# A change to a kernel

A Trainium2 kernel in Tile. Each change is traced through the code before it is run; then its result is given, and at the end why.

## The inputs

From the reference program:

~~~python
kernel_name = 'mk_conv_preact_d2_conv_nchw48_42d280'
~~~

The reference program's inputs, by name, type and shape:

~~~text
x: float32 [1, 48, 256, 256]
L0_conv_w_qkv: float32 [144, 48]
L0_conv_w_dw: float32 [144, 1, 3, 3]
L0_conv_temperature: float32 [8, 1, 1]
L0_conv_w_proj: float32 [48, 48]
L1_conv_Ws: float32 [3, 64, 64]
L1_conv_Hs: float32 [3, 64, 64]
L1_conv_Cs: float32 [3, 48, 48]
~~~

## The kernel

This version passes the check below. Parts that the changes do not touch are left out, as marked.

~~~python
import math
from contextlib import ExitStack
import concourse.bass as bass
import concourse.tile as tile
from concourse import mybir
from concourse._compat import with_exitstack
from concourse.masks import make_identity
F32 = mybir.dt.float32
F32R = mybir.dt.float32r
AF = mybir.ActivationFunctionType
ALU = mybir.AluOpType
AX = mybir.AxisListType
PSUM = bass.MemoryType.PSUM
DRAM = bass.MemoryType.DRAM
C = 48
H = W = 256
HALF = H // 2
P2 = 2 * C
SP3 = 4
PF = 128
KS = 4
KK = KS * KS
NH = 8
HD = C * KK // NH
NT = (H // KS) * (W // KS)
NBORDER = (H // KS + 2) * (W // KS + 2) - NT
EPS = 1e-5
TMAX = 60.0
CH = 7
CR = 9
HC = 3 * C // NH
NP1 = CH * HC
NZ = NP1 // 3
PX = W // KS
H0 = 2
M0 = H0 * HC
M1 = (NH - H0) * HC
GROUPS = [(0, H0), (H0, NH)]
NOT = 2
SR = 4
# ... lines 41 to 46 stand in the diff
    tc: tile.TileContext,
    x: bass.AP,
    w_qkvT: bass.AP,
    w_dw: bass.AP,
    temp: bass.AP,
    w_projT: bass.AP,
# ... lines 53 to 56 left out
    hmat: bass.AP,
    chead: bass.AP,
    out: bass.AP,
):
    nc = tc.nc
    xc = x.rearrange("b c y x -> (b c) y x")
# ... lines 63 to 72 stand in the diff
    make_identity(nc, ident)
    plain = const.tile([128, 2], F32, name="plain")
    nc.vector.memset(plain[:, 0:1], 0.0)
    nc.vector.memset(plain[:, 1:2], 1.0)
    ones = const.tile([1, 1], F32, name="ones")
    nc.vector.memset(ones, 1.0)
    tb = const.tile([1, NH], F32, name="tb")
    nc.gpsimd.dma_start(out=tb, in_=temp.rearrange("h a b -> (a b) h"))
    rows_of = [[slice(s * 64 + k, (s + 1) * 64, SP3) for k in range(3)] for s in range(2)]
    plain = const.tile([128, 2], F32, name="plain")
    nc.vector.memset(plain[:, 0:1], 0.0)
    nc.vector.memset(plain[:, 1:2], 1.0)
    gm = const.tile([PF, PF], F32, name="gm")
    wq = const.tile([PF, 64], F32, name="wq")
    nc.vector.memset(wq, 0.0)
# ... lines 88 to 96 stand in the diff
        twice = ini.tile([C, 64 + C], F32, name="twice")
        nc.vector.memset(twice, 0.0)
        w48 = ini.tile([C, 3 * C], F32, name="w48")
        nc.gpsimd.dma_start(out=w48, in_=w_qkvT)
        g48 = ini.tile([C, C], F32, name="g48")
        nc.gpsimd.dma_start(out=g48, in_=gmat[0:C, 0:C])
        p48 = ini.tile([C, C], F32, name="p48")
        nc.gpsimd.dma_start(out=p48, in_=w_projT)
        unit = ident[:C, :C].rearrange("c (i k) -> c i k", k=3)
        for s in range(2):
# ... lines 107 to 109 left out
            nc.vector.tensor_copy(twice[:, s * 64 : s * 64 + C], ident[:C, :C])
        nc.vector.tensor_add(spread, one_half[:, 0], one_half[:, 1])
        def through(lhsT, rhs, more=()):
            ps = ips.tile([128, 512], F32, name="ips")
            ps = ps[: lhsT.shape[1], : rhs.shape[1]]
            pairs = [(lhsT, rhs), *more]
            for i, (a, b) in enumerate(pairs):
                nc.tensor.matmul(ps, lhsT=a, rhs=b, start=(i == 0), stop=(i + 1 == len(pairs)))
            return ps
        def by_head(w, h0, h1):
            return w.rearrange("p (z h e) -> p z h e", z=3, h=NH)[:, :, h0:h1]
        def mixed(w, n):
            return w[:, : n * HC].rearrange("p (h z e) -> p z h e", h=n, z=3)
        ps = through(spread, w48)
        nc.vector.tensor_copy(mixed(wq, H0), by_head(ps, 0, H0))
        ps = through(twice, w48)
        nc.vector.tensor_copy(mixed(wr, NH - H0), by_head(ps, H0, NH))
        nc.vector.tensor_copy(fold, through(one_half[:, 0], twice))
        gs = ini.tile([C, PF], F32, name="gs")
        nc.vector.tensor_copy(gs, through(g48, spread))
        nc.vector.tensor_copy(gm, through(spread, gs))
        wt = ini.tile([C, 2, P2], F32, name="wt")
        nc.vector.memset(wt, 0.0)
        ps = ips.tile([128, 512], F32, name="ips")
        nc.tensor.transpose(ps[:C, :C], p48, ident[:C, :C])
# ... lines 135 to 140 stand in the diff
            src = plain[:, int(value) : int(value) + 1].rearrange("p (u v) -> p u v", u=1)
            eng.copy(t, src.to_broadcast([128, a, b]))
# ... lines 143 to 156 stand in the diff
    rstd0 = const.tile([PF, 1], F32, name="rstd0")
# ... lines 158 to 167 stand in the diff
        pm = pspool.tile([PF, 1], F32, name="pm", tag="pstat")
        nc.tensor.matmul(pm, lhsT=gm, rhs=mv[:, 0:1], start=True, stop=True)
        behind()
        nc.vector.tensor_copy(mean, pm)
        d = pool.tile([PF, 1], F32, name="gsd")
        nc.vector.tensor_sub(d, mv[:, 0:1], mean)
        e = pool.tile([PF, 1], F32, name="gse")
        nc.vector.scalar_tensor_tensor(e, d, d, mv[:, 1:2], ALU.mult, ALU.add)
        pv = pspool.tile([PF, 1], F32, name="pv", tag="pstat")
        nc.tensor.matmul(pv, lhsT=gm, rhs=e, start=True, stop=True)
        behind()
# ... lines 179 to 181 left out
        nc.scalar.activation(g, f, AF.Sqrt)
        nc.vector.reciprocal(rstd, g)
    def both_halves(t, y, n):
        return [t[:, s * HALF + y : s * HALF + y + n, :] for s in range(2)]
    def begin(to, rows, engs, into=True):
        for k in range(3):
            for s in range(2):
                a, b = (to[rows_of[s][k]], rows[s][k::3])
                engs[s % len(engs)].dma_start(out=a if into else b, in_=b if into else a)
    order = [(3, 0), (3, 1), (2, 0), (2, 1), (1, 1), (1, 0), (0, 1), (0, 0)]
    def both_parts(t, k, y, n):
        yw, i = order[k]
        y += yw * WS + i * TP // PX * KS
        return [t[:, y + s * (WS // 2) : y + s * (WS // 2) + n, :] for s in range(2)]
    class Strip:
        def __init__(self, j):
            self.j = j
        def load(self):
            self.xs = cv.tile([64 + C, SR, W], F32, name="xs", bufs=2)
            for s, rows in enumerate(both_halves(xc, SR * self.j, SR)):
                nc.sync.dma_start(out=self.xs[s * 64 : s * 64 + C], in_=rows)
        def run(self, pool):
            self.ot = ots[self.j % len(ots)]
            for i in range(0, SR, 2):
                ps = pool.tile([128, 2, 512], F32, name="big")
                for s in range(2):
                    r = slice(s * 64, s * 64 + C)
                    nc.tensor.matmul(
                        ps[:M1, s, :],
# ... lines 211 to 215 left out
                nc.scalar.activation(
                    self.ot[:, :, i : i + 2, 1 : W + 1],
                    ps[:M1].rearrange("p s (a b) -> p s a b", a=2),
                    AF.Identity,
                    bias=bias[:M1, 1:2],
                )
        def store(self):
# ... lines 223 to 255 stand in the diff
                self.acc,
                self.pad[:, dy : dy + KS, dx : dx + W],
                dwt[:, self.h, tap : tap + 1],
                self.acc,
                ALU.mult,
# ... lines 261 to 267 stand in the diff
            nc.vector.tensor_reduce(self.ss, self.sq.rearrange("p a (x b) -> p x a b", b=KS), AX.XY, ALU.add)
# ... lines 269 to 284 stand in the diff
            z = self.pool.tile([NP1, PX], F32, name="z", bufs=self.bufs)
            nc.vector.tensor_mul(z, y, y)
            nc.vector.tensor_mul(z, z, n)
            nc.vector.scalar_tensor_tensor(z, z, -10.0 / 3.0, z, ALU.add, ALU.mult)
            nc.vector.scalar_tensor_tensor(y, z, 5.0, y, ALU.add, ALU.mult)
            nc.vector.tensor_mul(z, y, y)
            nc.vector.scalar_tensor_tensor(z, z, -0.5 * 0.375**2, n, ALU.mult, ALU.mult)
            nc.vector.scalar_tensor_tensor(y, z, 1.5, y, ALU.add, ALU.mult)
            nc.vector.tensor_scalar(y, y, nmul3[:, self.h : self.h + 1], nadd, ALU.mult, ALU.add)
            self.y = y
        def scale(self):
            acc = self.acc.rearrange("p a (x b) -> p a x b", b=KS)
            y = self.y.rearrange("p (u x v) -> p u x v", u=1, v=1).to_broadcast([NP1, KS, PX, KS])
            nc.vector.tensor_tensor(acc, acc, y, ALU.mult)
        def patches(self):
            self.o = self.pool.tile([NP1, KK, PX], F32, name="o", bufs=self.bufs)
            nc.scalar.copy(
                self.o.rearrange("p (a b) x -> p a b x", a=KS), self.acc.rearrange("p a (x b) -> p a b x", b=KS)
            )
        def high(self):
            self.oh = self.pool.tile([NP1, KK, PX], F32R, name="oh", bufs=self.bufs)
            nc.scalar.copy(self.oh, self.o)
        def low(self, eng=nc.vector):
            self.ol = self.pool.tile([NP1, KK, PX], F32R, name="ol", tag="t4", bufs=self.bufs)
            eng.tensor_sub(self.ol, self.o, self.oh.bitcast(F32))
        def store(self, parts=(0, 1, 2), eng=nc.gpsimd):
            px = slice(self.r * PX, (self.r + 1) * PX)
            for i in parts:
                p = slice(2 * NZ, NP1) if i == 2 else slice(0, 2 * NZ)
                eng.dma_start(
                    out=qkv[self.h][i].rearrange("z j (c k) n -> (z j c) k n", k=KK)[p, :, px],
                    in_=(self.o if i == 2 else (self.ol if i else self.oh).bitcast(F32))[p],
                )
# ... lines 318 to 346 stand in the diff
                nc.tensor.matmul(
                    ps[:, i, :],
                    lhsT=qt[:, r, q0 : q0 + 128],
                    rhs=kts[2 * j + i][:, r // 2, :],
                    start=(r == 0),
                    stop=(r == 2),
                )
    def depthwise_all(h):
        rows = [Depthwise(h, r) for r in range(CR + 1)]
        rows[0].load()
        for i, d in enumerate(rows):
            if i < CR:
                rows[i + 1].load()
            d.first()
            for t in range(1, 9):
# ... lines 362 to 408 stand in the diff
            for y in (0, H + 1):
                nc.gpsimd.dma_start(out=t[:, y, :], in_=zr[: (h1 - h0) * HC])
        xr = xnp.tile([PF, HALF, W], F32, name="xr")
        parts = [8, 24, 32, 32, 16, 8, 4, 4]
        st0 = cst.tile([PF, HALF * W // 512, 6], F32, name="st0")
        for i, LR in enumerate(parts):
            j = sum(parts[:i])
            fill(xr[:, j : j + LR, :], nc.vector if i in (0, 2) else nc.scalar)
            begin(xr[:, j : j + LR, :], both_halves(xc, j, LR), (nc.sync, nc.scalar))
        for j in range(0, HALF, 16):
            for i in range(0, 16, 2):
                nc.vector.bn_stats(st0[:, (j + i) // 2, :], xr[:, j + i : j + i + 2, :].rearrange("p a b -> p (a b)"))
        group_stats(st0, mean0, rstd0, cst, nps)
        for g, w in enumerate((wq, wr)):
            if g:
                both = cst.tile([64 + C, 2], F32, name="both")
                pf = nps.tile([64 + C, 2], F32, name="pf", tag="pstat")
# ... lines 426 to 429 left out
            m = w.shape[1]
            pb = nps.tile([128, 1], F32, name="pb0", tag="pstat")
            if g:
                nc.tensor.matmul(pb[:m], lhsT=w[:C], rhs=both[:C, 0:1], start=True, stop=True)
            for o in (0, 64) if g == 0 else ():
# ... lines 435 to 483 stand in the diff
                        y = c * QR + n * OR + i
                        nc.tensor.matmul(
                            ps[c * 64 : (c + 1) * 64, s, :],
                            lhsT=wq[r],
                            rhs=xr[r, y : y + 2, :].rearrange("p a b -> p (a b)"),
                            start=True,
# ... lines 490 to 496 stand in the diff
            for c in range(2):
# ... lines 498 to 503 stand in the diff
    NX = 3
    one = attention.enter_context(tc.tile_pool(name="one", bufs=2, space=PSUM))
    ots = [cv.tile([M1, 2, SR, W + 2], F32, name=f"ot{i}") for i in range(NOT)]
    def edges():
        for t in ots:
            nc.gpsimd.memset(t[:, :, :, 0:1], 0.0)
            nc.gpsimd.memset(t[:, :, :, W + 1 : W + 2], 0.0)
    with tc.If(nc.values_load(large) > 0):
        edges()
        with tc.tile_pool(name="sps", bufs=2, space=PSUM) as sps:
            for j in range(HALF // SR):
                w = Strip(j)
# ... lines 516 to 522 stand in the diff
        ) as mps:
            for h in range(NH):
                kts = []
                for m in range(NM):
                    kt = mk.tile([128, 2, 512], F32R, name="mkt")
                    load_keys(kt, h, m)
                    kts.append(kt)
                for nb in range(NB):
# ... lines 531 to 534 left out
                    for j in range(4):
                        ps = mps.tile([128, 2, 512], F32, name="mps")
                        logits(ps, qt, kts, nb % 2 * 128, j)
                        cut = mq.tile([128, 1024], F32, name="cut")
                        nc.vector.tensor_scalar(
                            cut, ps.rearrange("p a b -> p (a b)"), 1.0, 0.0, ALU.mult, ALU.max, accum_out=mx[:, j : j + 1]
                        )
# ... lines 542 to 549 stand in the diff
        NK = 4
        NS = 3
        LOADS = (1, 2, 4, 5, 7, 8)
        RP = TP // PX * KS
        NG = NB // G
        keys, queries, values, oaccs = {}, {}, {}, {}
        def load_key(h, m, eng=nc.sync):
            keys[h, m] = ah.tile([128, 2, 512], F32R, name="kt", bufs=14)
            load_keys(keys[h, m], h, m, eng)
        def load_query(h, g):
            queries[h, g] = ah.tile([128, 3, 256], F32R, name="qt", bufs=2)
# ... lines 561 to 567 stand in the diff
            for i in range(4):
                nc.tensor.transpose(ps[:, i, :], values[h, m][:, i * 128 : (i + 1) * 128], ident[:HD, :HD])
            vT = ah.tile([128, 4, HD], F32, name="vT", bufs=8)
            nc.scalar.copy(vT, ps)
            values[h, m] = vT
        border = ao.tile([128, 1], F32, name="border")
        nc.vector.memset(border, math.log(NBORDER))
        def scores(h, *nbs, behind=None):
            blocks = []
            for nb in nbs:
# ... lines 578 to 581 left out
                blocks.append((h, nb, e, zs))
            kts = [keys[h, m] for m in range(NM)]
            for j in range(4):
                for h, nb, e, zs in blocks:
                    b = h * NB + nb
                    ps = big.tile([128, 2, 512], F32, name="big")
                    logits(ps, queries[h, nb // 2], kts, nb % 2 * 128, j)
                    nc.scalar.activation(
                        e[:, j * 1024 : (j + 1) * 1024],
                        ps.rearrange("p a b -> p (a b)"),
# ... lines 592 to 595 left out
                if j == 0 and behind:
                    behind()
            return blocks
        def normalised(h, nb, e, zs):
            zt = asm.tile([128, 1], F32, name="zt")
            nc.vector.tensor_reduce(zt, zs, AX.X, ALU.add)
            rz = asm.tile([128, 1], F32, name="rz")
            nc.vector.reciprocal(rz, zt)
            vn = asm.tile([128, HD], F32, name="vn")
            nc.vector.tensor_scalar_mul(vn, values[h, nb // 4][:, nb % 4, :], rz)
            return e, vn
        def parts_of(slot):
            q, j = divmod(slot, NS)
            return q * (NS + 1) + j, q * (NS + 1) + NS, j
        def weigh(h, g, blocks, pair):
            ps = big.tile([128, 2, 512], F32, name="big")
            for u in range(2):
                m, last, j = parts_of(2 * pair + u)
                for i, (e, vn) in enumerate(blocks):
                    for p in range(NS + 1):
                        c, n = (p, m) if p < NS else (j, last)
                        nc.tensor.matmul(
                            ps[p * 32 : (p + 1) * 32, u, :],
# ... lines 619 to 623 left out
            if g == 0:
                oaccs[h, pair] = ao.tile([128, 2, 512], F32, name="oacc", bufs=4)
                nc.vector.tensor_copy(oaccs[h, pair], ps)
                return
            old = oaccs[h, pair]
            if h == NH - 1 and g == NG - 1 and pair == 2:
                oaccs[h, pair] = pe.tile([128, 2, 512], F32, name="last")
            nc.vector.tensor_add(oaccs[h, pair], ps, old)
        def store(h, pair):
            T = 512 // TP
# ... lines 634 to 639 stand in the diff
                    eng.dma_start(
                        out=rows.rearrange("t c n -> c t n"),
                        in_=oaccs[h, pair][p0:p1, u, :].rearrange("c (t n) -> c t n", t=T),
                    )
        def load_pot0(ki, half, c0, c1, eng):
            w, i = order[0]
            src = os_[(w * 2 + i) * 2 + half].rearrange("(c k) n -> c k n", k=KK)
            r = half * C
            eng.dma_start(out=pot0[ki][r + c0 : r + c1], in_=src[c0:c1, ki * KS : (ki + 1) * KS, :])
# ... lines 649 to 654 left out
        strips = [Strip(j) for j in range(HALF // SR)]
        with tc.manual_schedule():
            load_query(0, 1)
            strips[0].load()
            block, other = scores(0, 0, 1)
            for h in range(NH):
                more = h + 1 < NH
                rows = {r: Depthwise(h + 1, r) for r in range(CR + 1)} if more else {}
                for g in range(NG):
                    p, d, n = rows.get(g - 2), rows.get(g - 1), rows.get(g)
                    if not more and g == 0:
                        convolution.close()
                        early = ExitStack()
                        pe = early.enter_context(tc.tile_pool(name="pe", bufs=1, side="right"))
                        xts = [pe.tile([PF, RP, W], F32, name=f"xt{t}") for t in range(NX)]
                        for t in xts:
                            nc.gpsimd.memset(t, 1.0)
                        pot0 = [ah.tile([128, 2, 512], F32R, name="kt", bufs=14) for _ in range(KS)]
# ... lines 673 to 675 left out
                    if more and CR + 2 <= g < CR + 6:
                        for m in range(2 if g < CR + 5 else 1):
                            load_value(h + 1, (g - CR - 2) * 2 + m)
                    if h > 0 and g == 1:
                        load_value(h, NM - 1)
                    if more and CR + 3 <= g < CR + 6:
                        for m in range(2):
                            load_key(h + 1, (g - CR - 3) * 2 + m)
                    blocks = [normalised(*block)]
                    if h or g:
                        (other,) = scores(h, g * G + 1, behind=p and p.norm)
                    if p:
                        p.root()
# ... lines 689 to 693 left out
                    elif more:
                        load_query(h + 1, g + 2 - NG)
                    if p:
                        p.scale()
                    if d:
                        for t in range(1, 4):
                            d.tap(t)
# ... lines 701 to 755 left out
        def project(k, pot, part, xt, new):
            R = xt.shape[1]
            PY = R // KS
            xv = xt.rearrange("p (py ki) x -> p ki py x", ki=KS)
            for ki in range(KS):
                ps = new(PY)
# ... lines 762 to 774 left out
        def in_big(n):
            ps = big.tile([128, 2, 512], F32, name="big")
# ... lines 777 to 783 left out
    HW = WS // 2
    PR = 8
    NPC = HW // PR
    CF = 64
    units = [(yw, xh) for yw in range(H // WS) for xh in range(2)]
# ... lines 789 to 791 left out
    def load_piece(yw, i, s, y, n, eng):
        y0 = yw * WS + s * HW + i * PR + y
        for k in range(3):
            eng.dma_start(out=piece(yw, i)[rows_of[s][k], y : y + n, :], in_=x1s[k::3, y0 : y0 + n, :])
    with tc.tile_pool(name="pjx", bufs=1) as pjx, tc.tile_pool(name="pj", bufs=1) as pj, tc.tile_pool(name="pjs", bufs=1) as pjs, tc.tile_pool(
        name="pps", bufs=3, space=PSUM
    ) as pps, tc.tile_pool(name="pp1", bufs=1, space=PSUM) as pp1:
# ... lines 799 to 811 left out
        at = pjs.tile([64, PF], F32, name="at")
# ... lines 813 to 819 left out
        for k, xus_k in enumerate(xus, 1):
            yw, i = order[k]
            ot = pots[k % 3]
# ... lines 823 to 841 left out
        with tc.manual_schedule(engines={mybir.EngineType.PE}):
# ... lines 843 to 856 left out
    with tc.tile_pool(name="lz", bufs=2) as lz, tc.tile_pool(name="lr", bufs=6) as lr, tc.tile_pool(name="ly", bufs=2) as ly, tc.tile_pool(name="ps1", bufs=2, space=PSUM) as ps1, tc.tile_pool(
        name="ps2", bufs=1, space=PSUM
    ) as ps2, tc.tile_pool(name="ps3", bufs=1, space=PSUM) as ps3:
# ... lines 860 to 895 left out
        def over_c(u):
# ... lines 897 to 899 left out
            for p in range(NPC):
                xq = piece(yw, p)
                for g, (y0, n) in enumerate(((0, 3), (3, 3), (6, 2))):
# ... lines 903 to 914 left out
                    to, src = zv[:, :, y : y + n, :], pa[:, :, : n * T3 * C].rearrange("p s (y k) -> p s y k", y=n)
                    copy = nc.scalar.copy if (p * 3 + g) % (4 if u else 2) == 1 else nc.vector.tensor_copy
# ... lines 917 to 953 left out
        def residual(u, q, pc):
# ... lines 955 to 957 left out
            rv = rt[:, :, cols].rearrange("p (s i) x -> p s i x", s=2)
# ... lines 959 to 966 left out
        with tc.manual_schedule():
# ... lines 968 to 973 left out
            late = None
            for u in range(NU):
                yw, xh = units[u]
                ahead = over_c(u + 1) if u + 1 < NU else iter(())
                for q in range(NQ):
# ... lines 979 to 989 left out
                    late = u, q
            over_h(*late)
def kernel(**inputs):
# ... lines 993 to 996 left out
    half = _np.arange(P2) // C
# ... lines 998 to 1017 left out
    for name, a in given:
        a = _np.ascontiguousarray(a)
        arrays[f"in_{name}_dram"] = a
        args.append(nc.dram_tensor(f"in_{name}_dram", a.shape, mybir.dt.from_np(a.dtype), kind="ExternalInput").ap())
    args.append(nc.dram_tensor("out_0_dram", (1, C, H, W), F32, kind="ExternalOutput").ap())
# ... lines 1023 to 1026 left out
~~~

## The check

Each version is built for the chip and then run in the instruction-level simulator with its race detector on. The run must end, and the outputs must be finite and agree with the reference within bounds. A version can fail by a data race, a semaphore race, a deadlock, NaN or inf, wrong values, a read of memory that it has not written, or a refusal by the build. The simulator fills memory that was never written with NaN and refuses most reads of bytes that still belong to an earlier tile. Tile gives a tile its slot at its first write; tiles of one tag take their slots in the order in which the code first writes them, while other ready work may be reordered; a deadlock over slots is found when the kernel is built.

## Change 1, to the kernel above

~~~diff
--- before.py
+++ after.py
@@ -41,6 +41,12 @@
 TP = 256
 T3 = 3
 WS = 64
+HE = HC // 3
+BR = 16
+BQ = 4
+QR = HALF // 2
+BI = (BR + 2) * HE
+BN = 4 * PX
 @with_exitstack
 def conv_preact_kernel(
     ctx: ExitStack,
@@ -63,10 +69,11 @@
     oc = out.rearrange("b c y x -> (b c) y x")
     const = ctx.enter_context(tc.tile_pool(name="const", bufs=1))
     dram = ctx.enter_context(tc.tile_pool(name="dram", bufs=1, space=DRAM))
-    TR = 2 * CR * KS + (CH - 1) * CR * KS
+    TR = H + BR * BQ + 2
     CN = CR * PX
     t1 = [dram.tile([(h1 - h0) * HC, TR, W + 2], F32, name=f"t1_{h0}") for h0, h1 in GROUPS]
-    qkv = [dram.tile([3, 3, CH, HD, CN + PX], F32, name=f"qkv{h}") for h in range(NH)]
+    qkv = [None] + [dram.tile([3, 3, CH, HD, CN + PX], F32, name=f"qkv{h}") for h in range(1, NH)]
+    qkv0 = dram.tile([3, 3, 4, HD, BQ, BN], F32, name="qkv0")
     os_ = dram.tile([NT // TP, C * KK, TP], F32, name="os_")
     x1s = dram.tile([C, H, W], F32, name="x1s")
     ident = const.tile([128, 128], F32, name="ident")
@@ -88,9 +95,17 @@
     wr = const.tile([64 + C, M1], F32, name="wr")
     wp = const.tile([P2, PF], F32, name="wp")
     spread = const.tile([C, PF], F32, name="spread")
+    same = const.tile([NP1, NP1], F32, name="same")
+    nmul = const.tile([NP1, NH], F32, name="nmul")
+    nadd = const.tile([NP1, 1], F32, name="nadd")
+    nmul3 = const.tile([NP1, NH], F32, name="nmul3")
     taps = ExitStack()
     early_only = taps.enter_context(tc.tile_pool(name="diag", bufs=1))
     fold = early_only.tile([PF, 64 + C], F32, name="fold")
+    band = early_only.tile([BI, 3, 3, HD], F32, name="band")
+    same4 = early_only.tile([HD, HD], F32, name="same4")
+    temp0 = early_only.tile([HD, 1], F32, name="temp0")
+    dws = w_dw.rearrange("(z h e) i a b -> z e h (i a b)", z=3, h=NH)
     with tc.tile_pool(name="ini", bufs=1, side="right") as ini, tc.tile_pool(name="ips", bufs=2, space=PSUM) as ips:
         one_half = ini.tile([C, 2, PF], F32, name="half")
         nc.vector.memset(one_half, 0.0)
@@ -135,6 +150,75 @@
         for s in range(2):
             nc.vector.tensor_copy(wt[:, s, s * C : (s + 1) * C], ps[:C, :C])
         nc.vector.tensor_copy(wp, through(wt[:, 0], one_half[:, 0], [(wt[:, 1], one_half[:, 1])]))
+        w27 = ini.tile([HE, 3, 9], F32, name="w27")
+        for z in range(3):
+            nc.gpsimd.dma_start(out=w27[:, z, :], in_=dws[z][:, 0, :])
+        pick6 = ini.tile([HE, BR + 2, HE], F32, name="pick6")
+        nc.vector.tensor_copy(
+            pick6, ident[:HE, :HE].rearrange("k (u c) -> k u c", u=1).to_broadcast([HE, BR + 2, HE])
+        )
+        dwk = ini.tile([BI, 3, 3, 3], F32, name="dwk")
+        nc.vector.tensor_copy(
+            dwk.rearrange("p z a b -> p (z a b)"),
+            through(pick6.rearrange("k y c -> k (y c)"), w27.rearrange("c z t -> c (z t)")),
+        )
+        moved = ini.tile([BI, 3, HD], F32, name="moved")
+        for dy in range(3):
+            nc.vector.tensor_copy(
+                moved[:, dy, :].rearrange("p (l c k) -> p l c k", l=4, c=HE),
+                ident[:BI, dy * HE : dy * HE + HD].rearrange("p (l k c) -> p l c k", l=4, c=HE),
+            )
+        for z in range(3):
+            for dx in range(3):
+                to = band[:, z, dx, :]
+                for dy in range(3):
+                    at = moved[:, dy, :]
+                    if dy == 0:
+                        nc.vector.tensor_scalar_mul(to, at, dwk[:, z, dy, dx : dx + 1])
+                    else:
+                        nc.vector.scalar_tensor_tensor(to, at, dwk[:, z, dy, dx : dx + 1], to, ALU.mult, ALU.add)
+        pick4 = ini.tile([4, 4, HD // 4], F32, name="pick4")
+        nc.vector.tensor_copy(
+            pick4, ident[:4, :4].rearrange("k (l u) -> k l u", u=1).to_broadcast([4, 4, HD // 4])
+        )
+        pick4 = pick4.rearrange("k l u -> k (l u)")
+        nc.vector.tensor_copy(same4, through(pick4, pick4))
+        tabs = const.tile([1, 2], F32, name="tabs")
+        nc.vector.tensor_reduce(tabs[:, 0:1], tb, AX.X, ALU.max)
+        nc.vector.tensor_reduce(tabs[:, 1:2], tb, AX.X, ALU.min, negate=True)
+        tlarge = const.tile([1, 1], F32, name="tlarge")
+        nc.vector.tensor_reduce(tlarge, tabs, AX.X, ALU.max)
+        large = const.tile([1, 1], mybir.dt.int32, name="large")
+        nc.vector.tensor_single_scalar(large, tlarge, TMAX, ALU.is_gt)
+        pick = ini.tile([2 * CH, NP1], F32, name="pick")
+        nc.vector.memset(pick, 0.0)
+        nc.vector.tensor_copy(
+            pick.rearrange("k (z j c) -> k z j c", j=CH, z=3)[:, 0:2],
+            ident[: 2 * CH, : 2 * CH]
+            .rearrange("k (z j u) -> k z j u", j=CH, u=1)
+            .to_broadcast([2 * CH, 2, CH, 6]),
+        )
+        pk = ips.tile([128, 512], F32, name="ips")[:NP1, :NP1]
+        nc.tensor.matmul(pk, lhsT=pick, rhs=pick, start=True, stop=True)
+        nc.vector.tensor_copy(same, pk)
+        row = ini.tile([1, NH + 1, NP1], F32, name="row")
+        rv = row.rearrange("u i (z j c) -> u i z j c", j=CH, z=3)
+        nc.vector.memset(row, 0.0)
+        for i in range(NH):
+            nc.vector.tensor_copy(
+                rv[:, i, 0], tb[:, i : i + 1].rearrange("u (j c) -> u j c", j=1).to_broadcast([1, CH, 6])
+            )
+        nc.vector.memset(rv[:, :NH, 1], 1.0)
+        nc.vector.memset(rv[:, NH, 2], 1.0)
+        pr = ips.tile([128, 512], F32, name="ips")[:NP1, : NH + 1]
+        for i in range(NH + 1):
+            nc.tensor.matmul(pr[:, i : i + 1], lhsT=row[:, i, :], rhs=ones, start=True, stop=True)
+        nc.vector.tensor_copy(nmul, pr[:, :NH])
+        nc.vector.tensor_copy(nadd, pr[:, NH : NH + 1])
+        nc.vector.tensor_scalar_mul(nmul3, nmul, 0.375)
+        one4 = ini.tile([1, HD], F32, name="one4")
+        nc.vector.memset(one4, 1.0)
+        nc.vector.tensor_copy(temp0, through(one4, tb[:, 0:1]))
     def fill(t, eng, value=0.0):
         if eng is nc.scalar:
             _, a, b = t.shape
@@ -143,14 +227,10 @@
         else:
             eng.memset(t, value)
     dwt = const.tile([NP1, NH, 9], F32, name="dwt")
-    dws = w_dw.rearrange("(z h e) i a b -> z e h (i a b)", z=3, h=NH)
     for z in range(3):
         for j in range(CH):
             p = (z * CH + j) * 6
             nc.gpsimd.dma_start(out=dwt[p : p + 6], in_=dws[z])
-    diag = early_only.tile([NP1, 9, NP1], F32, name="diag")
-    for t in range(9):
-        nc.gpsimd.tensor_scalar_mul(diag[:, t, :], ident[:NP1, :NP1], dwt[:, 0, t : t + 1])
     nmx = const.tile([128, NH * NT // 128], F32, name="nmx")
     nc.vector.memset(nmx, 0.0)
     mean0 = const.tile([PF, 1], F32, name="mean0")
@@ -158,10 +238,6 @@
     mean1 = const.tile([PF, 1], F32, name="mean1")
     rstd1 = const.tile([PF, 1], F32, name="rstd1")
     bias = const.tile([128, 2], F32, name="bias")
-    same = const.tile([NP1, NP1], F32, name="same")
-    nmul = const.tile([NP1, NH], F32, name="nmul")
-    nadd = const.tile([NP1, 1], F32, name="nadd")
-    nmul3 = const.tile([NP1, NH], F32, name="nmul3")
     def group_stats(st, mean, rstd, pool, pspool, behind=lambda: None):
         mv = pool.tile([PF, 2], F32, name="mv")
         nc.vector.bn_aggr(mv, st.rearrange("p n s -> p (n s)"))
@@ -223,33 +299,20 @@
             for s, rows in enumerate(both_halves(t1[1][:, 1:, :], SR * self.j, SR)):
                 nc.sync.dma_start(out=rows, in_=self.ot[:, s])
     class Depthwise:
-        def __init__(self, h, r, pool=None):
+        def __init__(self, h, r):
             self.h, self.r = h, r
-            self.pool, self.bufs = (pool, 4) if pool else (cv, 1)
-        def load(self, engs=(nc.sync,)):
+            self.pool, self.bufs = cv, 1
+        def load(self):
             g = [i for i, (h0, h1) in enumerate(GROUPS) if h0 <= self.h < h1][0]
             c0 = (self.h - GROUPS[g][0]) * HC
             self.pad = self.pool.tile([NP1, KS + 2, W + 2], F32, name="pad", bufs=2 * self.bufs)
             rows = t1[g][c0 : c0 + HC, self.r * KS : self.r * KS + CH * CR * KS, :]
             rows = rows.rearrange("(z c) (j y) x -> z j c y x", z=3, j=CH)[:, :, :, : KS + 2, :]
             for z in range(3):
-                engs[z % len(engs)].dma_start(out=self.pad[z * NZ : (z + 1) * NZ], in_=rows[z])
+                nc.sync.dma_start(out=self.pad[z * NZ : (z + 1) * NZ], in_=rows[z])
         def first(self):
             self.acc = self.pool.tile([NP1, KS, W], F32, name="acc", bufs=2)
             nc.scalar.mul(self.acc, self.pad[:, 0:KS, 0:W], dwt[:, self.h, 0:1])
-        def taps_on_tensor(self, diag, ps):
-            for i in range(2):
-                for tap in range(9):
-                    dy, dx = divmod(tap, 3)
-                    y = dy + 2 * i
-                    nc.tensor.matmul(
-                        ps[:, i, :],
-                        lhsT=diag[:, tap, :],
-                        rhs=self.pad[:, y : y + 2, dx : dx + W],
-                        start=(tap == 0),
-                        stop=(tap == 8),
-                    )
-            self.acc = ps.rearrange("p i (a x) -> p (i a) x", a=2)
         def tap(self, tap):
             dy, dx = divmod(tap, 3)
             nc.vector.scalar_tensor_tensor(
@@ -261,7 +324,7 @@
                 ALU.add,
             )
         def square(self):
-            self.sq = self.pool.tile([NP1, KS, W], F32, name="sq", tag="t4" if self.bufs == 1 else "sq", bufs=self.bufs)
+            self.sq = self.pool.tile([NP1, KS, W], F32, name="sq", tag="t4", bufs=self.bufs)
             nc.scalar.activation(self.sq, self.acc, AF.Square)
         def reduce(self):
             self.ss = self.pool.tile([NP1, PX], F32, name="ss", bufs=self.bufs)
@@ -269,16 +332,10 @@
         def norm(self):
             self.pn = one.tile([NP1, PX], F32, name="pn", tag="one")
             nc.tensor.matmul(self.pn, lhsT=same, rhs=self.ss, start=True, stop=True)
-        def root(self, on_scalar=False):
+        def root(self):
             n = self.pool.tile([NP1, PX], F32, name="n", bufs=2)
             nc.vector.tensor_scalar_max(n, self.pn, 1e-24)
             y = self.pool.tile([NP1, PX], F32, name="y", bufs=2)
-            if on_scalar:
-                nc.scalar.activation(n, n, AF.Sqrt)
-                nc.vector.reciprocal(y, n)
-                nc.vector.tensor_scalar(y, y, nmul[:, self.h : self.h + 1], nadd, ALU.mult, ALU.add)
-                self.y = y
-                return
             nc.vector.tensor_scalar(
                 y.bitcast(mybir.dt.int32), n.bitcast(mybir.dt.int32), -0.5, 1597463007.0, ALU.mult, ALU.add
             )
@@ -318,29 +375,33 @@
     NB = NT // 128
     G = 2
     NM = NT // 512
-    def load(to, src, n0, n1, eng=nc.sync):
+    def load(to, h, i, z, n0, n1, eng=nc.sync, r0=0, r1=HD):
+        if h == 0:
+            b, n = divmod(n0, KS * BN)
+            src = qkv0[i, z].rearrange("l r b n -> b r l n")[b, r0:r1, n // BN : (n + n1 - n0) // BN, :]
+            eng.dma_start(out=to.rearrange("p (l n) -> p l n", n=BN), in_=src)
+            return
+        src = qkv[h][i, z]
         n = n0
         while n < n1:
             j = min(n // CN, CH - 1)
             m = min(n1, (j + 1) * CN if j < CH - 1 else NT)
-            eng.dma_start(out=to[:, n - n0 : m - n0], in_=src[j, :, n - j * CN : m - j * CN])
+            eng.dma_start(out=to[:, n - n0 : m - n0], in_=src[j, r0:r1, n - j * CN : m - j * CN])
             n = m
     def load_keys(kt, h, m, eng=nc.sync):
         col = m * 512, (m + 1) * 512
-        k0, k1 = (qkv[h][i, 1] for i in range(2))
         to = kt.bitcast(F32)
-        load(to[0:HD, 0, :], k0, *col, eng)
-        load(to[HD:128, 0, :], k1[:, 0:32], *col, eng)
-        load(to[0:64, 1, :], k1[:, 32:], *col, eng)
-        load(to[64:128, 1, :], k1[:, 32:], *col, eng)
+        load(to[0:HD, 0, :], h, 0, 1, *col, eng)
+        load(to[HD:128, 0, :], h, 1, 1, *col, eng, 0, 32)
+        load(to[0:64, 1, :], h, 1, 1, *col, eng, 32)
+        load(to[64:128, 1, :], h, 1, 1, *col, eng, 32)
     def load_queries(qt, h, g):
         col = g * 256, (g + 1) * 256
         to = qt.bitcast(F32)
         for i in range(2):
-            qi = qkv[h][i, 0]
-            load(to[0:HD, i, :], qi, *col)
-            load(to[HD:128, i, :], qi[:, 0:32], *col)
-            load(to[i * 64 : (i + 1) * 64, 2, :], qi[:, 32:], *col)
+            load(to[0:HD, i, :], h, i, 0, *col)
+            load(to[HD:128, i, :], h, i, 0, *col, nc.sync, 0, 32)
+            load(to[i * 64 : (i + 1) * 64, 2, :], h, i, 0, *col, nc.sync, 32)
     def logits(ps, qt, kts, q0, j):
         for i in range(2):
             for r in range(3):
@@ -362,47 +423,73 @@
                 d.tap(t)
             for f in (d.square, d.reduce, d.norm, d.root, d.scale, d.patches, d.high, d.low, d.store):
                 f()
-    def depthwise_first():
-        with tc.tile_pool(name="dg", bufs=1) as dg, tc.tile_pool(name="dps", bufs=3, space=PSUM) as dps:
-            rows = [Depthwise(0, r, dg) for r in range(CR + 1)]
-            on_tensor = [r for r in range(CR + 1) if r % 2 == 0 or r == CR]
-            def on_row(r):
-                if r in on_tensor:
-                    rows[r].taps_on_tensor(diag, dps.tile([NP1, 2, 512], F32, name="dps"))
-                else:
-                    rows[r].first()
-                    for t in range(1, 9):
-                        rows[r].tap(t)
-            for d in rows[:2]:
-                d.load((nc.sync, nc.scalar))
-            for d in rows[2:6]:
-                d.load()
-            with tc.manual_schedule(engines={mybir.EngineType.PE}):
-                on_row(0)
-                for i in range(0, CR + 1, 2):
-                    if i + 1 not in on_tensor:
-                        on_row(i + 1)
-                    on_row(min(i + 2, CR))
-                    for d in rows[i + 6 : i + 8]:
-                        d.load()
-                    for d in rows[i : i + 2]:
-                        late = d.r >= CR - 1
-                        d.square()
-                        d.reduce()
-                        d.norm()
-                        d.root(on_scalar=True)
-                        d.scale()
-                        d.patches()
-                        d.high()
-                        d.store((0,), nc.sync)
-                        d.low(nc.vector if late else nc.gpsimd)
-                        d.store((1,), nc.sync if late else nc.gpsimd)
-                        d.store((2,), nc.gpsimd if late else nc.sync)
+    class Banded:
+        def __init__(self, b, z, pad, spare):
+            self.b, self.z, self.pad, self.spare = b, z, pad, spare
+        def load(self):
+            rows = t1[0][self.z * HE : (self.z + 1) * HE]
+            for q in range(4):
+                y = q * QR + self.b * BR
+                nc.sync.dma_start(
+                    out=self.pad[0 : BR * HE, q, :], in_=rows[:, y : y + BR, :].rearrange("c y x -> y c x")
+                )
+            for y in range(BR, BR + 2):
+                y0 = self.b * BR + y
+                src = rows[:, y0 : y0 + H, :].rearrange("c (q y) x -> c q y x", q=4)[:, :, 0, :]
+                nc.sync.dma_start(out=self.pad[y * HE : (y + 1) * HE], in_=src)
+        def taps(self, pool, half):
+            if half == 0:
+                self.ps = pool.tile([HD, 2, 512], F32, name="bps")
+            to = self.ps[:, half, :].rearrange("p (q k x) -> p q x k", q=2, k=KS)
+            for dx in range(3):
+                nc.tensor.matmul(
+                    to,
+                    lhsT=band[:, self.z, dx, :],
+                    rhs=self.pad[:, half * 2 : half * 2 + 2, dx : dx + W].rearrange("p q (x k) -> p q x k", k=KS),
+                    start=(dx == 0),
+                    stop=(dx == 2),
+                )
+            self.acc = self.ps.rearrange("p i (q k x) -> p (i q) k x", q=2, k=KS)
+        def square(self):
+            self.sq = self.spare["sq"]
+            nc.scalar.activation(
+                self.sq.rearrange("p q n -> p (q n)"), self.ps.rearrange("p i n -> p (i n)"), AF.Square
+            )
+        def reduce(self):
+            self.ss = small.tile([HD, 4, PX], F32, name="ss4")
+            nc.vector.tensor_reduce(self.ss, self.sq.rearrange("p q (k x) -> p q x k", k=KS), AX.X, ALU.add)
+        def norm(self, pool):
+            self.pn = pool.tile([HD, BN], F32, name="pn4")
+            nc.tensor.matmul(self.pn, lhsT=same4, rhs=self.ss.rearrange("p q x -> p (q x)"), start=True, stop=True)
+        def root(self):
+            n = small.tile([HD, BN], F32, name="n4")
+            nc.vector.tensor_scalar_max(n, self.pn, 1e-24)
+            nc.scalar.activation(n, n, AF.Sqrt)
+            self.y = small.tile([HD, BN], F32, name="y4")
+            nc.vector.reciprocal(self.y, n)
+            if self.z == 0:
+                nc.vector.tensor_scalar_mul(self.y, self.y, temp0)
+        def scale(self):
+            self.o = self.spare["o"]
+            y = self.y.rearrange("p (q u x) -> p q u x", q=4, u=1).to_broadcast([HD, 4, KS, PX])
+            nc.vector.tensor_tensor(self.o.rearrange("p k (q x) -> p q k x", q=4), self.acc, y, ALU.mult)
+        def copy(self):
+            self.o = self.spare["o"]
+            nc.scalar.copy(self.o.rearrange("p k (q x) -> p q k x", q=4), self.acc)
+        def high(self):
+            self.oh = self.spare["oh"].bitcast(F32R)
+            nc.scalar.copy(self.oh, self.o)
+        def low(self):
+            self.ol = self.spare["ol"].bitcast(F32R)
+            nc.vector.tensor_sub(self.ol, self.o, self.oh.bitcast(F32))
+        def store(self, i, eng):
+            o = (self.o if i == 2 else (self.ol if i else self.oh).bitcast(F32))
+            eng.dma_start(out=qkv0[i, self.z].rearrange("l (a k) b n -> b (l a) k n", k=KS)[self.b], in_=o)
     with tc.tile_pool(name="xn", bufs=1) as xnp, tc.tile_pool(name="cst", bufs=1) as cst, tc.tile_pool(
         name="oip", bufs=1
-    ) as oip, tc.tile_pool(
-        name="nps", bufs=2, space=PSUM
-    ) as nps, tc.tile_pool(name="pw", bufs=3, space=PSUM) as pw:
+    ) as oip, tc.tile_pool(name="small", bufs=2) as small, tc.tile_pool(
+        name="nps", bufs=1, space=PSUM
+    ) as nps, tc.tile_pool(name="pw", bufs=1, space=PSUM) as pw, tc.tile_pool(name="pu", bufs=2, space=PSUM) as pu:
         zr = cst.tile([128, W + 2], F32, name="zr")
         nc.gpsimd.memset(zr, 0.0)
         for (h0, h1), t in zip(GROUPS, t1):
@@ -435,49 +522,19 @@
                 nc.tensor.matmul(pb[o : o + m], lhsT=w[:64], rhs=mean0[:64], start=True, stop=True)
             m = 128 if g == 0 else m
             nc.vector.tensor_scalar_mul(bias[:m, g : g + 1], pb[:m], -1.0)
-        tabs = const.tile([1, 2], F32, name="tabs")
-        nc.vector.tensor_reduce(tabs[:, 0:1], tb, AX.X, ALU.max)
-        nc.vector.tensor_reduce(tabs[:, 1:2], tb, AX.X, ALU.min, negate=True)
-        tlarge = const.tile([1, 1], F32, name="tlarge")
-        nc.vector.tensor_reduce(tlarge, tabs, AX.X, ALU.max)
-        large = const.tile([1, 1], mybir.dt.int32, name="large")
-        nc.vector.tensor_single_scalar(large, tlarge, TMAX, ALU.is_gt)
-        pick = cst.tile([2 * CH, NP1], F32, name="pick")
-        nc.vector.memset(pick, 0.0)
-        nc.vector.tensor_copy(
-            pick.rearrange("k (z j c) -> k z j c", j=CH, z=3)[:, 0:2],
-            ident[: 2 * CH, : 2 * CH]
-            .rearrange("k (z j u) -> k z j u", j=CH, u=1)
-            .to_broadcast([2 * CH, 2, CH, 6]),
-        )
-        pk = nps.tile([NP1, NP1], F32, name="pk", tag="pstat")
-        nc.tensor.matmul(pk, lhsT=pick, rhs=pick, start=True, stop=True)
-        nc.vector.tensor_copy(same, pk)
-        row = cst.tile([1, NH + 1, NP1], F32, name="row")
-        rv = row.rearrange("u i (z j c) -> u i z j c", j=CH, z=3)
-        nc.vector.memset(row, 0.0)
-        for i in range(NH):
-            nc.vector.tensor_copy(
-                rv[:, i, 0], tb[:, i : i + 1].rearrange("u (j c) -> u j c", j=1).to_broadcast([1, CH, 6])
-            )
-        nc.vector.memset(rv[:, :NH, 1], 1.0)
-        nc.vector.memset(rv[:, NH, 2], 1.0)
-        pr = nps.tile([NP1, NH + 1], F32, name="pr", tag="pstat")
-        for i in range(NH + 1):
-            nc.tensor.matmul(pr[:, i : i + 1], lhsT=row[:, i, :], rhs=ones, start=True, stop=True)
-        nc.vector.tensor_copy(nmul, pr[:, :NH])
-        nc.vector.tensor_copy(nadd, pr[:, NH : NH + 1])
-        nc.vector.tensor_scalar_mul(nmul3, nmul, 0.375)
         OR = 4
-        QR = HALF // 2
-        ois = [oip.tile([128, 2, OR, W + 2], F32, name=f"oi{i}") for i in range(5)]
+        NQ1 = QR // OR
+        ois = [oip.tile([128, 2, OR, W + 2], F32, name=f"oi{i}") for i in range(4)]
         for t in ois:
             nc.gpsimd.memset(t[:, :, :, 0:1], 0.0)
             nc.gpsimd.memset(t[:, :, :, W + 1 : W + 2], 0.0)
-        for n in range(QR // OR):
-            ot = ois[n % len(ois)]
+        done = []
+        def mix(n):
+            ot = ois[len(done) % len(ois)]
+            first = len(done) < AHEAD
             for i in range(0, OR, 2):
-                ps = pw.tile([128, 2, 512], F32, name="pw")
+                of = pu if first and (len(done) * 2 + i // 2) % 3 else pw
+                ps = of.tile([128, 2, 512], F32, name="pw", tag="bps" if of is pu else "pw")
                 for c in range(2):
                     for s in range(2):
                         r = slice(s * 64, (s + 1) * 64)
@@ -490,7 +547,7 @@
                             stop=True,
                         )
                 dst, src = ot[:, :, i : i + 2, 1 : W + 1], ps.rearrange("p s (a b) -> p s a b", a=2)
-                if i:
+                if i and first:
                     nc.vector.tensor_scalar_add(dst, src, bias[:, 0:1])
                 else:
                     nc.scalar.activation(dst, src, AF.Identity, bias=bias[:, 0:1])
@@ -498,6 +555,55 @@
                 to = t1[0][:, 1 : H + 1, :].rearrange("c (s y) x -> c s y x", s=2)
                 to = to[:, :, c * QR + n * OR : c * QR + (n + 1) * OR, :]
                 (nc.gpsimd if c else nc.sync).dma_start(out=to, in_=ot[c * 64 : c * 64 + M0])
+            done.append(n)
+        def spare(p, y, n=4):
+            return xr[:p, y : y + n, :].rearrange("p a b -> p (a b)")
+        AHEAD = 8
+        pads = [spare(BI, y, 5)[:, : 4 * (W + 2)].rearrange("p (q x) -> p q x", q=4) for y in (60, 65, 70, 75)]
+        spares = [
+            {k: spare(HD, y).rearrange("p (q n) -> p q n", q=4) for k, y in ys.items()}
+            for ys in (dict(sq=8, o=0, oh=16, ol=124), dict(sq=12, o=4, oh=80, ol=20))
+        ]
+        units = []
+        for b in range(BQ):
+            for z in (1, 0, 2):
+                units.append(Banded(b, z, pads[len(units) % len(pads)], spares[len(units) % 2]))
+        behind = {0: [7], 1: [8], 2: [9, 10], 3: [11], 4: [12], 5: [13], 6: [14]}
+        LEAD = 3
+        with tc.manual_schedule():
+            for n in [NQ1 - 1, *range(AHEAD - 1)]:
+                mix(n)
+                if n == 5:
+                    for u in units[:LEAD]:
+                        u.load()
+            for k, u in enumerate([*units, None]):
+                before = units[k - 1] if k else None
+                scaled = before and before.z < 2
+                if u:
+                    u.taps(pu, 0)
+                if scaled:
+                    before.norm(nps)
+                    before.root()
+                    before.scale()
+                for n in behind.get(k, ()):
+                    mix(n)
+                if scaled:
+                    before.high()
+                    before.store(0, nc.scalar)
+                if u:
+                    u.taps(pu, 1)
+                    if k + LEAD < len(units):
+                        units[k + LEAD].load()
+                if scaled:
+                    before.low()
+                    before.store(1, nc.gpsimd)
+                if u and u.z < 2:
+                    u.square()
+                    u.reduce()
+                elif u:
+                    u.copy()
+                    u.store(2, nc.scalar)
+    taps.close()
     attention = ExitStack()
     convolution = ExitStack()
     cv = convolution.enter_context(tc.tile_pool(name="cv", bufs=1, side="right"))
@@ -516,7 +622,7 @@
                 w.load()
                 w.run(sps)
                 w.store()
-        for h in range(NH):
+        for h in range(1, NH):
             depthwise_all(h)
         with tc.tile_pool(name="mk", bufs=NM) as mk, tc.tile_pool(name="mq", bufs=2) as mq, tc.tile_pool(
             name="mps", bufs=2, space=PSUM
@@ -542,8 +648,6 @@
                     b = h * NB + nb
                     nc.vector.tensor_reduce(nmx[:, b : b + 1], mx, AX.X, ALU.max, negate=True)
     edges()
-    depthwise_first()
-    taps.close()
     with tc.tile_pool(name="ahead", bufs=2) as ah, tc.tile_pool(name="ae", bufs=3) as ae, tc.tile_pool(
         name="asm", bufs=6
     ) as asm, tc.tile_pool(name="ao", bufs=1) as ao, tc.tile_pool(name="big", bufs=3, space=PSUM) as big:
@@ -561,7 +665,7 @@
             load_queries(queries[h, g], h, g)
         def load_value(h, m):
             vt = ah.tile([HD, 4 * 128], F32, name="vt")
-            load(vt, qkv[h][2, 2], m * 512, (m + 1) * 512)
+            load(vt, h, 2, 2, m * 512, (m + 1) * 512)
             values[h, m] = vt
         def turn(h, m):
             ps = one.tile([128, 4, HD], F32, name="pst", tag="one")
@@ -634,6 +738,15 @@
             for u in range(2):
                 m, last, j = parts_of(2 * pair + u)
                 for p0, p1, n, c in ((0, HD, m, 0), (HD, 128, last, j * 32)):
+                    if h == 0:
+                        b, l = n // 2, n % 2 * 2
+                        rows = os_.rearrange("(q w) r (l x) -> w r l q x", w=4, x=PX)[b % 2 * 2 + b // 2]
+                        for v in range(2):
+                            nc.gpsimd.dma_start(
+                                out=rows[c : c + p1 - p0, l + v],
+                                in_=oaccs[h, pair][p0:p1, u, v * BN : (v + 1) * BN].rearrange("c (q x) -> c q x", q=4),
+                            )
+                        continue
                     rows = os_.rearrange("(w t v) c n -> w v t c n", v=2, t=T)[n // 2, n % 2]
                     rows = rows[:, h * HD + c : h * HD + c + p1 - p0, :]
                     eng = (nc.sync, nc.scalar, nc.gpsimd)[(2 * pair + u) % 3] if h == NH - 1 else nc.gpsimd
~~~

### Trace

1. Hunks in order.
- Constants: `HE`=6, `BR`=16, `BQ`=4, `QR`=64, `BI`=108, `BN`=256; `HD`=96.
- `TR` goes from 288 to 322; new `qkv0` [3,3,4,96,4,256]; `qkv[0]` is None.
- `same`, `nmul`, `nadd`, `nmul3`, `large` move into the `ini` block; `band`, `same4`, `temp0` are built there; `diag` goes.
- `Depthwise` loses its head-0 branches; `load` gains an `h == 0` path.
- `Banded` replaces `depthwise_first`; PSUM pools `nps` 1, `pw` 1, `pu` 2; SBUF pool `small`.
- `mix(n)` with four `ois`; pads and spares are views of `xr`; a `manual_schedule` interleaves them.
- The depthwise loop in the `If` body starts at head 1; `store` gets an `h == 0` path.

2. PSUM space. `nps`: tags `pstat` and `pn4` ([96,256] fp32, 1 KiB), one bank each. `pw`: [128,2,512], 2 banks. `pu`: tag `bps` in both uses, 2 × 2 banks. The sum is 2+2+4 = 8, exactly the limit. Any further tag in `nps` would lie in left-out lines, such as 426 to 429 or 179 to 181.

3. SBUF space. `xr` is 131072 B. `ois` fall from 5 × 8256 to 4 × 8256. `small` adds 3 × 1024 × 2 = 6144. `band` 3456 + `same4` 384 replace `diag` 4536. The net change in this phase is a fall of about 2.8 KiB.

4. Setup. `dwk` comes from `through(pick6, w27)`: K=6, M=108, N=27; partition (y,c) holds channel c's taps. `moved[:, dy]` reads `ident` columns dy·6 to dy·6+95, at most 107, inside 128. Column (l,c,k) selects partition (4l+k+dy)·6+c, at most 17·6+5 = 107. So `band` maps pad row y+dy to output row y=4l+k, channel c. All SBUF operands start at partition 0. `pick4` gives 24-wide blocks, so `same4` sums over (c,k) of one l. `tb` and `ones` are written above the block, which covers the moved reads.

5. Slot cycle on `bps`? First eight mixes, index `len(done)*2 + i//2` = 0..15: multiples of 3 go to `pw`, the rest to `pu`; each is evacuated at once. In the unit loop, `taps(k,0)` takes a slot while unit k−1 holds the other. It needs unit k−2's slot, last read by `scale` in trip k−1 or `copy` in trip k−2, both earlier in program order. Later mixes have `first` false and use `pw` only. No cycle forms.

6. Are the `t1[0]` rows written before each `Banded.load`? `mix(n)` writes t1 rows q·64+4n+1 to q·64+4n+4. Band b reads q·64+16b to q·64+16b+17.
- b=0: row q·64 comes from mix 15 (or `zr` for q=0); row 17 needs mix 4. Loads come after mix 15,0..5.
- b=1 (units 3,4,5, loaded in trips 0,1,2): rows 16..33; row 33 is mix 8. Unit 3 is loaded in trip 0, after `behind[0] = [7]` only. Mix 8 comes in trip 1.

That count needs checking. Mix n covers 4n+1..4n+4: mix 7 covers 29..32, mix 8 covers 33..36. The second loop runs `for y in range(BR, BR + 2)`, so y = 16, 17 and `y0 = self.b * BR + y` = 32, 33. `rows[:, y0 : y0 + H, :]` split with q=4 and `[:, :, 0, :]` reads rows y0+64q: 33, 97, 161, 225. Row 33 is image row 32, written by `to[:, :, c * QR + n * OR : ...]` with n·4 = 32, n = 8.

7. Program order around that read. The opening loop is `[NQ1 - 1, *range(AHEAD - 1)]` = 15,0,1,...,6. Trip k=0: `u.taps(pu, 0)`; `before` is None; `behind.get(0)` gives `mix(7)`; `u.taps(pu, 1)`; then `units[0 + LEAD].load()`, which is `units[3]`. Units are built b-major over z in (1,0,2), so `units[3]` is `Banded(1, 1, ...)`, b=1. At that point `done` is 15,0..7. The DMA for y=17 is traced before `mix(8)`, which stands in trip 1 (`1: [8]`).

The only earlier writes into `t1[0]` are rows 0 and 257 from `zr` and the nine mixes; none touches rows 33, 97, 161, 225. In the dependency history the later write by mix 8 follows this read as write-after-read, so the read gets unwritten DRAM on every schedule. By the check's description those bytes are NaN in the simulator.

8. Other bands, for comparison. Unit 4 (trip 1) loads after mix 8: complete. Unit 6 (b=2, trip 3) needs rows 32..49; row 49 is mix 12, while trip 3 has reached only mix 11 (`3: [11]`, `4: [12]`). The same fault appears again. Unit 9 (b=3, trip 6) needs rows 48..65: mix 14 is done in trip 6, and row 65 belongs to mix 0 of the next quarter or `zr` row 257, so it is covered. The same reasoning for b=0 uses mix 4, done. So units 3 and 6, both z=1 (keys), are hit.

9. Following the bad bytes. The DMA puts them in `pads[3]` partitions 102..107, all four q. In trip 3, `taps` contracts K=108 partitions of that pad against `band`; NaN times any weight, zero included, is NaN, so all 96 output partitions of `bps` become NaN. They pass through `square`, `norm`, `scale` into `qkv0[0,1]`, `qkv0[1,1]`, then through `load_keys` into every logit of head 0 and the output.

10. Do pads and spares overwrite `xr` rows still needed? `mix(n)` reads rows 4n..4n+3 and 64+4n..64+4n+3.
- Pads 0..2: rows 60..74, users mix 15, 0,1,2, done before n=5. Pad 3: 75..79, mix 2,3, done. Each needs 4·258 = 1032 of 1280 elements.
- Spares: rows 0..23 (mix 0..5), 80..83 (mix 4), 124..127 (mix 15), all before trip 0.
These views are safe, and Tile orders the reuse within the tile.

11. Remaining places. The slice `y0 + H` reaches 48+17+256 = 321, within `TR` = 322. The `h == 0` `load`: n0=512 gives b=0, n=512, l 2..3; n0=256·7 gives b=1, n=768, l 3..3; in range. `qkv0` store views (l a) = 4·24 = 96 partitions against [96,4,256]. The `store` path: n=0..7, b=n//2, w = 0,2,1,3, `l + v` at most 3; band b with row l is patch row 16q+4b+l, which fits `os_` index with half as lowest factor as `load_pot0` reads it. `high` writes F32R through a bitcast view of the F32 tile `xr`; the Trainium skill does not say whether the build accepts that. The strided matmul output stays in one bank per half.

12. Weighing. The first certain fault is unit 3's load of t1 rows 33+64q before mix 8 writes them, repeated by unit 6. It is a DMA from never-written DRAM, not bytes of an earlier tile; the simulator fills such memory with NaN, so the copy likely proceeds and NaN surfaces in the trip-3 matmuls. A direct report of the unwritten read is the close alternative, and a build refusal over F32R or PSUM is possible but not shown. The forecast is failure by NaN.

Verdict before the run: it produces NaN or inf (chance of passing: 4 in 100).

### Result

The version produced NaN or inf.

~~~text
NonfiniteError: t1_0_60 has 6192 nan elements, 100%
~~~

## Trying a fix

Steps 6 to 8 found it. 6192 = 6 channels × 4 quarters × 258 columns, the `y = 17` DMA of `units[3]`, all unwritten. `behind` is at fault: mixes 7 and 8 must precede trip 0's load, and mix 12 trip 3's, for `units[6]`.

~~~diff
--- before.py
+++ after.py
@@ -569,5 +569,5 @@
             for z in (1, 0, 2):
                 units.append(Banded(b, z, pads[len(units) % len(pads)], spares[len(units) % 2]))
-        behind = {0: [7], 1: [8], 2: [9, 10], 3: [11], 4: [12], 5: [13], 6: [14]}
+        behind = {0: [7, 8], 1: [9], 2: [10, 11], 3: [12], 4: [13], 6: [14]}
         LEAD = 3
         with tc.manual_schedule():
~~~

Within a trip the mixes precede the load, so bands 1, 2 and 3 now find mixes 8, 12 and 14 done before their first loads. Each mix still runs once; pools and tiles are unchanged. The later mixes keep to `pw`, evacuated by ScalarE before its next use, so no slot cycle appears. The main risk is a second fault, hidden so far, in head 0's later path through `qkv0` or `os_`; the layouts recounted agree. Chance of passing: 77 in 100.

The patched version passed the check.

The run confirms that the patched order satisfies the check; it was not run on a chip. The patch cures the fault and keeps change 1's interleaving. Moving `mix(8)` into trip 0, beside `mix(7)`, and leaving trip 5 without a mix gives up some of the spread of mixes over trips. The half of the patch for `units[6]` was not tested alone, and no other printed load needs it.

## Why change 1 failed

The rule comes from the dependency history that follows the code's order: Tile makes a read wait only for writes traced before it, so a read traced ahead of its producer has none. Before change 1, `depthwise_first()` stood after the whole mixing loop, so every row of `t1[0]` that it read was written first.

A chip would be harmed too (not run): stale DRAM bytes would stand in for the last halo row of bands 1 and 2, in each quarter, of head 0's key convolution.

The trace in hindsight. Steps 6 and 7 decided it and hold.

Step 12 is false in "NaN surfaces in the trip-3 matmuls": the message names `t1_0_60`, the DMA's source, so the run stopped at the load; step 9's path onward was not run. Step 9 is also false in "every logit of head 0": only the keys of bands 1 and 2 are hit, so the logits against the keys of bands 0 and 3 (`j` = 0 and 3 in the loop that calls `logits`) would stay finite.

Step 3 is false in "a fall of about 2.8 KiB": `pick` (504 B) and `row` (4536 B) also leave `cst`, so the fall is about 7.7 KiB.

Step 2 rested on left-out lines for the tags of `nps`. The build succeeded, which settles that doubt and the one over F32R written into `xr`. Step 8's second fault is absent from the patched version.

To carry over. When reads of a tile are interleaved with the writes that fill it, work out every row that each read touches, halo rows included, and confirm that the producer of each of those rows comes earlier in program order than the read.
